# A change to a kernel

A Trainium2 kernel in raw Bass. Each change is traced through the code before it is run; then its result is given, and at the end why.

## The inputs

From the reference program:

~~~python
kernel_name = 'mk_decoder_preln_d2_seqx_r8_9e7971'
~~~

The reference program's inputs, by name, type and shape:

~~~text
x: float32 [4, 512, 128]
ctx_1024: float32 [4, 77, 128]
L0_attn_qkv_w: float32 [128, 384]
L0_attn_qkv_b: float32 [384]
L0_attn_qn_scale: float32 [8]
L0_attn_qn_bias: float32 [8]
L0_attn_kn_scale: float32 [8]
L0_attn_kn_bias: float32 [8]
L0_attn_ttt_gate: float32 [128, 512]
L0_attn_ttt_val: float32 [128, 512]
L0_attn_ttt_proj: float32 [512, 128]
L0_attn_proj_w: float32 [128, 128]
L0_attn_proj_b: float32 [128]
L0_xattn_Wq: float32 [128, 128]
L0_xattn_bq: float32 [128]
L0_xattn_Wk: float32 [128, 128]
L0_xattn_bk: float32 [128]
L0_xattn_Wv: float32 [128, 128]
L0_xattn_bv: float32 [128]
L0_xattn_Wo: float32 [128, 128]
L0_xattn_bo: float32 [128]
L0_ffn_w_up: float32 [512, 128]
L0_ffn_w_down: float32 [128, 512]
L1_attn_Wc: float32 [1280, 128]
L1_attn_bc: float32 [1280]
L1_attn_Wo: float32 [128, 1024]
L1_attn_bo: float32 [128]
L1_xattn_Wq: float32 [128, 512]
L1_xattn_Wkv: float32 [128, 1024]
L1_xattn_Wout: float32 [512, 128]
L1_xattn_gm: float32 [128]
L1_xattn_bm: float32 [128]
L1_xattn_gl: float32 [128]
L1_xattn_bl: float32 [128]
L1_ffn_Wq: float32 [16, 128, 8]
L1_ffn_Wk: float32 [16, 128, 8]
L1_ffn_Wv: float32 [16, 128, 8]
L1_ffn_gate_W: float32 [128, 8]
L1_ffn_W1: float32 [8, 128, 512]
L1_ffn_b1: float32 [8, 512]
L1_ffn_W2: float32 [8, 512, 128]
L1_ffn_b2: float32 [8, 128]
L1_ffn_ln1_g: float32 [128]
L1_ffn_ln1_b: float32 [128]
L1_ffn_ln2_g: float32 [128]
L1_ffn_ln2_b: float32 [128]
~~~

## The kernel

This version passes the check below. Parts that the changes do not touch are left out, as marked.

~~~python
import numpy as np
import concourse.bass as bass
from concourse import mybir
from contextlib import ExitStack
F32 = mybir.dt.float32
BF16 = mybir.dt.bfloat16
F32R = mybir.dt.float32r
U32 = mybir.dt.uint32
ALU = mybir.AluOpType
ACT = mybir.ActivationFunctionType
AX = mybir.AxisListType
BATCH, SEQ, D = 4, 512, 128
P = 128
QT = SEQ // P
TILES = BATCH * QT
CTX = 77
HEADS, HD = 16, 8
PAIRS = 8
GROUPS, LANE = 4, 32
# ... lines 20 to 23 left out
VD = 64
XH, XD = 8, 64
XK = SEQ + CTX
# ... lines 27 to 30 left out
def decoder_kernel(nc, x, ctx_1024, qkv_w, qkv_b, qn_scale, qn_bias, kn_scale, kn_bias, ttt_gate, ttt_val,
# ... lines 32 to 35 left out
    with stack:
# ... lines 37 to 41 left out
        ident = sb("ident", [P, P])
# ... lines 43 to 83 left out
        OTA = sb("OTA", [P, 4096])
        with nc.sbuf_tensor("QSTACK", [P, PAIRS, SEQ], F32R) as QSTACK:
            pass
        KMA = sb("KMA", [P, 8 * XK])
# ... lines 88 to 90 left out
        PB = sb("PB", [P, 2, XK])
        YN = sb("YN", [P, QT, D])
        Y2 = sb("Y2", [P, QT, D])
        YT = sb("YT", [P, SEQ])
# ... lines 95 to 128 left out
        biasraw = PB[:, :, :].rearrange("p r n -> p (r n)")[:, 0:1024]
# ... lines 130 to 173 left out
        PSUM = stack.enter_context(nc.psum_tensor("PSUM", [P, 8, 512], F32))
        def bank(i, n=512):
            return PSUM[:, i, 0:n]
# ... lines 177 to 209 left out
            prep.append((srcs, dst, rows, after))
        group([vrow[:, :]], V[:, :], NVEC, None)
        group([w0raw[:, i, :] for i in range(4)], W0T[:, :, :])
        group([ttt_tile for ttt_tile in (proj[:, m, :] for m in range(M))], projT)
        group([wcraw[:, i * P:(i + 1) * P] for i in range(0, 4)], WcT[:, 0:512])
        group([wcraw[:, i * P:(i + 1) * P] for i in range(4, 8)], WcT[:, 512:1024])
        group([wcraw[:, i * P:(i + 1) * P] for i in range(8, 10)], WcT[:, 1024:1280])
        group([wo1raw[:, i * P:(i + 1) * P] for i in range(0, 4)], Wo1T[:, 0:4, :])
        group([wo1raw[:, i * P:(i + 1) * P] for i in range(4, 8)], Wo1T[:, 4:8, :])
        group([ctxraw[0:CTX, b, :] for b in range(BATCH)], CT_all[:, :, :], CTX)
        group([ctxn[0:CTX, b, :] for b in range(BATCH)], CN_all[:, :, :], CTX, "ctx")
        group([ternq[:, 0, i * P:(i + 1) * P] for i in range(4)], upT[:, :], P, "tern")
        group([ternq[:, 1, i * P:(i + 1) * P] for i in range(4)], downT[:, :, :], P, "tern")
        NPREP = len(prep)
        NLN = 7
        NTR = 6
        s_zero, s_brow = sem("value_pads_zero"), sem("value_bias_ready")
        s_ctx = sem("context_row_ready")
        s_bT, s_bTs = sem("rows_transposed"), sem("rows_T_ready")
        s_pow, s_powd = sem("square_sums_ready"), sem("roots_ready")
        s_rowdone = sem("row_done")
        (s_scores, s_max, s_exp, s_cmoved, s_turned, s_moved, s_values, s_outs) = (
            sem(w) for w in ("scores_ready", "maxima_ready", "exp_ready", "context_probs_T_ready", "probs_turned",
# ... lines 233 to 242 stand in the diff
                self.row, self.causal, self.opening = row, causal, opening.split()
                self.query_tiles = ((3,), (2, 0), (1,)) if causal else tuple((t,) for t in range(QT))
                self.key_chunks = ((0,), (1,), (2, 3)) if causal else tuple((c,) for c in range(QT))
                self.units = len(self.key_chunks)
            def tiles(self, b, k):
                return b * (4 + 3) * PAIRS + self.row * 4 * PAIRS + k
            def stacks(self, b, s):
                return (2 * b + self.row) * PAIRS + s
            def groups(self, b, v):
                return b * 12 + (8 if self.causal else 0) + v
            def width(self, t):
                return (t + 1) * P if self.causal else SEQ
            def first(self, c):
                return c * P if self.causal else 0
            def probsT(self, s, c):
                if self.causal:
                    col = self.key_column(c)
                    return self.unit_probsT(s, min(c, 2))[:, :, col:col + SEQ - c * P]
                at = (4 * s + c) % 7 * 1024
                return PTA[:, at:at + 1024].rearrange("p (e q) -> p e q", e=2)
            def unit_probsT(self, s, i):
                if not self.causal:
                    return self.probsT(s, i)
                at, w = (s % 3) * 2560 + (0, 1024, 1792)[i], (512, 384, 384)[i]
                return PTA[:, at:at + 2 * w].rearrange("p (e q) -> p e q", e=2)
# ... lines 268 to 279 left out
        def paired_tensor(pe, b, a, value, finish, project_values=None):
            T = nc.tensor
            def pick(i):
                keys, s0 = i % 2 == 0, 2 * (i // 2)
                pe.wait_ge(m_parts, 4 * (2 * b + a.row) + (2 if keys else 4))
                if i >= 2:
                    pe.wait_ge(m_stacked, a.stacks(b, i - 1))
                weights, parts = (PICKK, 2) if keys else (PICKQ, 0)
                shift = 2 if keys else 1
                for j in range(2):
                    at = P * (s0 + j)
                    T.matmul(bank(2 + 2 * (i % 2) + j), weights[:, at + shift:at + shift + P], PARTS[:, parts, :],
                             start=True, stop=False)
                    last = T.matmul(bank(2 + 2 * (i % 2) + j), weights[:, at:at + P], PARTS[:, parts + 1, :],
                                    start=False, stop=True)
                last.then_inc(m_picked, 1)
            def scores(n):
                s, i = n // a.units, n % a.units
                k = a.score_bank(n)
                if a.causal:
                    if i == 0 or n == 5:
                        pe.wait_ge(m_stacked, a.stacks(b, PAIRS if n == 5 else 2 * (s // 2) + 2))
                    if n >= 6:
                        pe.wait_ge(m_exp, a.tiles(b, n - 5))
                    elif n:
                        pe.wait_ge(m_max, a.tiles(b, min(n, 4)))
                else:
                    if i == 0 or n == 6:
                        pe.wait_ge(m_stacked, a.stacks(b, PAIRS if n == 6 else 2 * (s // 2) + 2))
                    if n:
                        pe.wait_ge(m_max, a.tiles(b, n if n < 6 else n - 1))
                for t in a.query_tiles[i]:
                    at, w = a.query_column(t), a.width(t)
                    for e in range(2):
                        rows = slice(64 * e, 64 * e + 64)
                        last = T.matmul(PSUM[:, k + e, at:at + w], QSTACK[rows, s, t * P:(t + 1) * P], KSTACK[rows, s, 0:w],
                                        start=True, stop=not a.causal)
                    if a.causal:
                        for keep, mask in ((ident_bf, causal_bf), (ident_sw, causal_sw)):
                            for e in range(2):
                                rows = slice(64 * e, 64 * e + 64)
                                last = T.matmul(PSUM[:, k + e, at + t * P:at + (t + 1) * P], keep[rows, :], mask[rows, :],
                                                start=False, stop=mask is causal_sw)
                last.then_inc(m_scores, 1)
            def turn_maxima(s):
                if s == 0 and not a.causal:
                    pe.wait_ge(s_d_vs, b * 8 + 8)
                pe.wait_ge(m_split, a.stacks(b, s + 1))
                if s >= 3 and not a.causal:
                    pe.wait_ge(m_inv, b * PAIRS + s - 2)
                elif s >= 1:
                    pe.wait_ge(m_rows, a.stacks(b, s))
# ... lines 332 to 336 left out
                last.then_inc(m_turned, 1)
            def scores_T(s, i):
                k = a.units * s + i
                if i == 0:
                    pe.wait_ge(m_rows, a.stacks(b, s + 1))
                if a.causal:
                    if k == 0:
                        pe.wait_ge(m_stacked, a.stacks(b, PAIRS))
                    elif k + 3 < a.units * PAIRS:
                        pe.wait_ge(m_max, a.tiles(b, k + 4))
                    else:
                        pe.wait_ge(m_exp, a.tiles(b, k - 2))
                elif k >= 1:
                    pe.wait_ge(m_exp, a.tiles(b, k))
                for c in a.key_chunks[i]:
                    at, w = a.key_column(c), SEQ - a.first(c)
                    for e in range(2):
                        rows = slice(64 * e, 64 * e + 64)
                        last = T.matmul(PSUM[:, a.scoresT_bank(k) + e, at:at + w], KSTACK[rows, s, c * P:(c + 1) * P],
                                        QSTACK[rows, s, a.first(c):SEQ], start=True, stop=True)
                last.then_inc(m_scoresT, 1)
            def sum_rows(k, src, start, stop):
                for e in range(2):
                    for t in range(QT):
                        last = T.matmul(PSUM[t * LANE:(t + 1) * LANE, k, 0:P], half_ones[:, 16 - 16 * e:48 - 16 * e],
                                        src(e)[:, t * P:(t + 1) * P], start=start and e == 0, stop=stop and e == 1)
                return last
            def sums(s):
                if s == PAIRS - 1:
                    for c in range(QT):
                        last = sum_rows(0, lambda e: a.probsT(s, c)[:, e, :], c == 0, c == QT - 1)
# ... lines 368 to 385 stand in the diff
                    scores(n)
            n = {"v": iter(range(8)), "p": iter(range(PAIRS)), "t": iter(range(7)), "x": iter(range(1))}
            for step in a.opening:
                {"v": project_values, "p": pick, "t": tile, "x": turn_maxima}[step](next(n[step]))
            if a.causal:
                for s in range(PAIRS):
                    ahead = 3 * s + 5
                    odd = s % 2 == 1
                    scores_T(s, 0)
                    tile(ahead)
                    if s and not odd:
                        value(s - 1, 1)
                    scores_T(s, 1)
                    tile(ahead + 1)
                    if s and not odd:
                        value(s - 1, 2)
                    if s + 1 < PAIRS:
                        turn_maxima(s + 1)
                    scores_T(s, 2)
                    tile(ahead + 2)
                    if odd:
                        value(s, 0)
                    elif s:
                        value(s - 1, 3)
                for c in range(1, QT):
                    value(PAIRS - 1, c)
                finish(0, 3)
                finish(3, 1)
                return
            for s in range(PAIRS):
                ahead = 4 * s + 7
                scores_T(s, 0)
                tile(ahead)
                if s:
                    value(s - 1, 3)
                scores_T(s, 1)
                tile(ahead + 1)
                value(s, 0)
                if s + 1 < PAIRS:
                    turn_maxima(s + 1)
# ... lines 426 to 433 stand in the diff
                if s:
                    sums(s - 1)
# ... lines 436 to 442 stand in the diff
        def paired_scalar(act, b, a, values=None):
            A = nc.scalar
            def stack_rows(i):
                keys, s0 = i % 2 == 0, 2 * (i // 2)
                act.wait_ge(m_picked, a.stacks(b, i + 1))
                k = 2 + 2 * (i % 2)
                if keys:
                    last = A.activation(KSTACK[:, s0:s0 + 2, :], PSUM[:, k:k + 2, :], ACT.Identity, bias=max_row[:, 0:1])
                else:
                    last = A.activation(QSTACK[:, s0:s0 + 2, :], PSUM[:, k:k + 2, :], ACT.Copy)
                last.then_inc(m_stacked, 1)
            def max_rows(s):
                act.wait_ge(m_turned, a.stacks(b, s + 1))
                for rows in (slice(0, P),) if a.causal else (slice(32, 64), slice(64, 96)):
                    last = A.activation(QSTACK[rows, s, :], PSUM[rows, 7, :], ACT.Copy)
                last.then_inc(m_rows, 1)
            def copy_out(v):
                act.wait_ge(m_values, a.groups(b, v + 1))
                A.activation(OT[:, v, :], bank(6), ACT.Copy).then_inc(m_outs, 1)
            n = {"v": iter(range(8)), "p": iter(range(PAIRS)), "x": iter(range(1))}
            for step in a.opening:
                if step in n:
                    {"v": values, "p": stack_rows, "x": max_rows}[step](next(n[step]))
            for s in range(PAIRS):
                for i in range(a.units):
                    k = a.units * s + i
                    act.wait_ge(m_scoresT, a.tiles(b, k + 1))
# ... lines 470 to 472 left out
                    elif k >= 7:
# ... lines 474 to 476 left out
                        else:
                            act.wait_ge(m_acc01, b * (PAIRS - 1) + s)
                    probs, at = a.unit_probsT(s, i), a.scoresT_bank(k)
                    A.activation(probs, PSUM[:, at:at + 2, 0:probs.shape[2]], ACT.Exp).then_inc(m_exp, 1)
                    if i == 0 and s and not a.causal:
                        copy_out(s - 1)
                    if i == 0 and s >= 3 and s % 2 and a.causal:
                        copy_out((s - 3) // 2)
                    if i == 1 and s + 1 < PAIRS:
                        max_rows(s + 1)
            copy_out(3 if a.causal else PAIRS - 1)
        def paired_vector(dve, b, a, values=None):
            Vv = nc.vector
            def maxima(n):
                s, i = n // a.units, n % a.units
                k = a.score_bank(n)
                dve.wait_ge(m_scores, a.tiles(b, n + 1))
                for t in a.query_tiles[i]:
                    at = a.query_column(t)
                    last = Vv.tensor_reduce(negmax[:, s % 2, t, :], PSUM[:, k:k + 2, at:at + a.width(t)], AX.X, ALU.max,
                                            negate=True)
                last.then_inc(m_max, 1)
            def split_maxima(s):
                parts = maxparts[:, s % 2, :, 32:96].rearrange("p t (e c) -> p t e c", e=2)
                dve.drain()
                Vv.tensor_copy(parts[:, :, :, 0], negmax[:, s % 2, :, :])
                dve.drain()
                Vv.tensor_tensor(parts[:, :, :, 1], negmax[:, s % 2, :, :], parts[:, :, :, 0].bitcast(F32), ALU.subtract)\
                    .then_inc(m_split, 1)
# ... lines 506 to 516 stand in the diff
                    if n % a.units == a.units - 1:
                        split_maxima(n // a.units)
            n = {"v": iter(range(8)), "t": iter(range(7))}
            for step in a.opening:
                if step in n:
                    {"v": values, "t": tile}[step](next(n[step]))
            if a.causal:
                for n in range(5, a.units * PAIRS):
                    tile(n)
# ... lines 526 to 541 stand in the diff
            for s in range(PAIRS - 1):
                pool.wait_ge(m_exp, a.tiles(b, 4 * s + 2))
                if s >= 2:
                    pool.wait_ge(m_sums, b * PAIRS + s - 1)
                total = acc[s % 2].rearrange("p (e q) -> p e q", e=2)
                g.tensor_tensor(total, a.probsT(s, 0), a.probsT(s, 1), ALU.add).then_inc(m_acc01, 1)
                for c in (2, 3):
                    pool.wait_ge(m_exp, a.tiles(b, 4 * s + c + 1))
                    pool.drain()
                    last = g.tensor_tensor(total, total, a.probsT(s, c), ALU.add)
                last.then_inc(m_acc, 1)
            pool.drain()
        def triangles(pool, b, a):
            for s in range(PAIRS):
                for c in range(4):
                    pool.wait_ge(m_exp, a.tiles(b, 3 * s + min(c, 2) + 1))
                    nc.gpsimd.tensor_tensor(tri_turn[:, 4 * s + c:4 * s + c + 1], ones_col[:, :], ones_col[:, :], ALU.mult)
                    block = a.probsT(s, c)[:, :, 0:P]
                    nc.gpsimd.affine_select(out=block, in_=block, compare_op=ALU.is_ge, fill=0.0, base=0,
                                            pattern=[[0, 2], [1, P]], channel_multiplier=-1).then_inc(m_tri, 1)
            pool.drain()
        s_b_k, s_b_v, s_b_q, s_b_ks, s_b_vs, s_b_qs, s_b_km, s_b_o = (sem("x0_" + n) for n in (
            "k", "v", "q", "k_biased", "v_biased", "q_scaled", "k_masked", "out"))
        s_c_u, s_c_g, s_c_r1, s_c_T, s_c_Ts, s_c_o = (sem("ffn_" + n) for n in (
            "up", "gelu", "rms", "turned", "moved", "down"))
        s_d_q, s_d_qb, s_d_v, s_d_vx, s_d_vs, s_d_o = (sem("a1_" + n) for n in (
            "qk", "qk_biased", "v", "v_sloped", "v_ready", "out"))
        s_e_q, s_e_qs, s_e_k, s_e_ks, s_e_v, s_e_vs, s_e_o = (sem("x1_" + n) for n in (
            "q", "q_ready", "k", "k_masked", "v", "v_ready", "out"))
        s_f_q, s_f_qs, s_f_v, s_f_vs, s_f_o, s_f_g, s_f_d, s_f_e, s_f_c, s_f_cT, s_f_cTs, s_f_b2 = (
            sem("f1_" + n) for n in ("qk", "qk_ready", "v", "v_ready", "attn", "gate",
                                     "top_gap", "top_exp", "combine", "combine_turned", "combine_T", "b2"))
        s_f_h, s_f_hs, s_f_dn, s_f_acc = (sem("moe_" + n) for n in ("hidden", "relu", "down", "added"))
        PSF = PSUM[:, :, :].rearrange("p b n -> p (b n)")
        VP = VPA[:, :].rearrange("p (t h c) -> p t h c", t=QT, h=HEADS)
        QS = QXA[:, 0:512]
        Qraw = QXA[:, 512:1024]
        Kraw = QXA[:, 1024:1536]
        KT0 = QXA[:, 1536:2048]
        FT = Kraw
# ... lines 582 to 588 stand in the diff
        lanes = lambda ap: ap.rearrange("p (j g c) -> p j g c", j=4, g=4)
        xsums = rsums[:, :, :].rearrange("p t h -> p (t h)")[:, 0:UNITS]
        PTe = PTA[:, :].rearrange("p (r k q) -> p r k q", r=3, k=5)
        OT = OTA[:, :].rearrange("p (g q) -> p g q", q=SEQ)
        V1 = VA[:, :].rearrange("p (k n) -> p k n", k=QT)
        VX = VA[:, 0:2560].rearrange("p (k n) -> p k n", k=5)
        HC = VA[:, 0:2048].rearrange("p (t n) -> p t n", t=QT)
        HTC = PTA[:, 0:2048].rearrange("p (t n) -> p t n", t=QT)
        HE = PTA[:, 0:4096].rearrange("p (r m n) -> p r m n", r=2, m=M)
        QX = QXA[:, :].rearrange("p (g q) -> p g q", q=SEQ)
        ssq = sb("ssq", [P, 2, QT])
        root = sb("root", [P, 2, QT])
        logit = sb("logit", [P, QT, E])
        top = sb("top", [P, QT, E])
        topi = sb("topi", [P, QT, E], U32)
        topf = logit[:, :, :]
        comb = sb("comb", [P, QT, E])
        comb2 = rsums[:, :, 0:E]
        tw = rsums[:, :, E:E + 4]
        combT = QXA[0:E, 512:1024]
        GM, BM, GL, BL, BQ0, BK0, BCQ, BCK = range(8)
        B1C = 8
        QSC, QBI, KSC, KBI = range(40, 44)
        block = stack.enter_context(nc.Block())
# ... lines 613 to 639 left out
        def _(sp):
            def load(dst, src, s):
                sp.dma_start(dst, src).then_inc(s, 16)
            for i, w in enumerate((x0_Wq, x0_Wk, x0_Wv, x0_Wo)):
                load(w0raw[:, i, :], w, s_w0)
            load(proj, ttt_proj.rearrange("(m p) d -> p m d", p=P), s_w0)
            load(wcraw.rearrange("p (t d) -> p t d", d=D), a1_Wc.rearrange("(t p) d -> p t d", p=P), s_w0)
            load(wo1raw, a1_Wo, s_w0)
            load(ctxraw[0:CTX, :, :], ctx_1024.rearrange("b s d -> s b d"), s_w0)
            load(upraw.rearrange("p (t d) -> p t d", d=D), w_up.rearrange("(t p) d -> p t d", p=P), s_w0)
            load(downraw, w_down, s_w0)
            load(X[:, :, :], x.rearrange("b (t p) d -> p (b t) d", p=P), s_x)
            load(wqkv, qkv_w, s_wt)
            load(gate, ttt_gate, s_wt)
            load(val, ttt_val, s_wt)
            load(pw, proj_w, s_wt)
            load(bqkv, qkv_b.partition_broadcast(P), s_wt)
            load(bproj, proj_b.partition_broadcast(P), s_wt)
            load(kscale8, kn_scale.partition_broadcast(P), s_wt)
            load(kbias8, kn_bias.partition_broadcast(P), s_wt)
            for i, w in enumerate((x0_bv, x0_bo, a1_bo, f1_g1, f1_c1, f1_g2, f1_c2)):
                load(bc[:, i, :], w.partition_broadcast(P), s_wr)
            load(biasraw[96:128, :], a1_bc[256:1280].partition_broadcast(32), s_wr)
            load(Wq1[:, :], x1_Wq, s_wr)
            load(Wkv1[:, :], x1_Wkv, s_wr)
            load(Wout1[:, :, :], x1_Wout.rearrange("(m p) d -> p m d", p=P), s_wr)
            for i, w in enumerate((f1_Wq, f1_Wk, f1_Wv)):
                load(WF[:, i, :, :], w.rearrange("h d f -> d h f"), s_wr)
            load(gateW[:, :], f1_gate, s_wr)
            load(b2r[:, :], f1_b2, s_wr)
            load(W1[:, :, :], f1_W1.rearrange("e d f -> d e f"), s_wr)
            load(W2[:, :, :, :].rearrange("p e m d -> p (e m) d"), f1_W2.rearrange("e (m p) d -> p (e m) d", p=P), s_wr)
            sp.wait_ge(s_const, 1)
            for dst, src in ((ident_sw, ident_bf), (causal_sw, causal_bf)):
# ... lines 674 to 679 stand in the diff
            sp.wait_ge(s_out, 16 * BATCH)
        N_W0, N_WT, N_WR = 16 * 22, 16 * 8, 16 * 18
        @block.gpsimd
        def _(pool):
            g = nc.gpsimd
            g.memset(ident[:, :], 0.0)
            g.memset(ones[:, :], 1.0)
            g.memset(head_mask[:, :], 1.0)
            g.memset(half_mask[:, :], 0.0)
            g.memset(causal_bf[:, :], 0.0)
            g.memset(neg_half[:, :], -0.5)
            g.memset(pos_half[:, :], 0.5)
            g.memset(KM0[:, :, :], 0.0)
            g.memset(lane_max[:, :, :].bitcast(F32), 0.0)
            g.memset(ones_col[:, :], 1.0)
            g.memset(half_ones[:, :], 0.0)
            g.memset(maxparts[:, :, :, :].bitcast(F32), 0.0)
            g.iota(iota_i[:, :], pattern=[[1, E]], base=0, channel_multiplier=0)
            pool.drain()
            g.tensor_copy(iota8[:, :], iota_i[:, :])
            g.memset(half_mask[0:64, 0:1], 1.0)
            g.memset(half_ones[:, 16:32], 1.0)
            pool.drain()
            g.memset(half_mask[64:128, 1:2], 1.0)
            pool.drain()
            g.affine_select(out=ident[:, :], in_=ident[:, :], compare_op=ALU.not_equal, fill=1.0, base=0,
# ... lines 706 to 711 left out
            g.tensor_copy(ident_r[:, :], ident[:, :])
            g.tensor_tensor(max_row[:, 0:1], ident[:, 32:33], ident[:, 33:34], ALU.add)
            g.tensor_tensor(max_row[:, 1:2], ident[:, 64:65], ident[:, 65:66], ALU.add)
# ... lines 715 to 717 left out
            g.tensor_tensor(max_row[:, 1:2], ident[:, 96:97], ident[:, 97:98], ALU.add)
            pool.drain()
            g.tensor_copy(bias_rows[:, :], max_row[:, 1:2].to_broadcast([P, P]))
# ... lines 721 to 723 left out
            g.tensor_copy(ident_bf[:, :], ident[:, :]).then_inc(s_const, 1)
# ... lines 725 to 727 left out
            def chunk(c, more):
# ... lines 729 to 731 left out
                g.tensor_tensor(kraw, qkvs[:, :, 1, :], kscale.unsqueeze(1).to_broadcast([P, QT, D]), ALU.mult)
                pool.drain()
                g.tensor_tensor(Kn[:, bass.ds(c * QT, QT), :], kraw, kbias.unsqueeze(1).to_broadcast([P, QT, D]), ALU.add)\
# ... lines 735 to 762 left out
            for i in range(2):
                for e in range(2):
                    rows = slice(96 * e, 96 * e + LANE)
                    g.affine_select(out=pq[:, :, rows], in_=pq[:, :, rows], compare_op=ALU.not_equal, fill=1.0,
                                    base=1 + 2 * i - LANE * e, pattern=[[-64, PAIRS], [-1, LANE]], channel_multiplier=4)
                    g.affine_select(out=pk[:, :, rows], in_=pk[:, :, rows], compare_op=ALU.not_equal, fill=1.0,
                                    base=2 + i - LANE * e, pattern=[[-64, PAIRS], [-1, LANE]], channel_multiplier=4)
# ... lines 770 to 781 left out
            g.tensor_tensor(biasraw[tail, :], biasraw[tail, :], ident[tail, 97:98].to_broadcast([32, 1024]), ALU.mult)
            g.tensor_tensor(BROW[tail, :], BROW[tail, :].bitcast(F32), ident[tail, 96:97].to_broadcast([32, 1024]), ALU.mult)
# ... lines 784 to 808 left out
        def _(pe):
# ... lines 810 to 814 left out
            for i, (srcs, dst, rows, after) in enumerate(prep):
# ... lines 816 to 821 left out
                for j, s in enumerate(srcs):
                    last = T.transpose(PSUM[:, i % 7, j * rows:(j + 1) * rows], s, ident[0:rows, 0:rows])
# ... lines 824 to 826 left out
            def turn_inputs(c):
                for j in range(QT):
                    pe.wait_ge(n_in.done, c * QT + (j + 1))
                    last = T.transpose(PSUM[:, 0, j * P:(j + 1) * P], YN[:, j, :], ident[:, :])
                last.then_inc(s_yT, 1)
            def chunk(c, more, first=False):
                pe.wait_ge(s_yTs, c + 1)
                for j in range(QT):
                    T.matmul(PSUM[:, 1 + j, 0:384], YT[:, j * P:(j + 1) * P], wqkv, start=True, stop=True)\
# ... lines 836 to 840 left out
                for w in range(2):
                    pe.wait_ge(s_qk, c + 1)
                    for j in range(QT):
                        last = T.transpose(PSUM[:, 5 + w, j * P:(j + 1) * P], qkvs[:, j, w, :], ident[:, :])
# ... lines 845 to 852 left out
            with pe.Fori(0, STEPS) as step:
# ... lines 854 to 861 left out
                for t in range(TILES):
                    n, par = step * TILES + t, t % 2
                    pe.wait_ge(s_h, n + 1)
                    for m in range(M):
                        last = T.transpose(PSUM[:, 2, m * P:(m + 1) * P], hh[par][:, m * P:(m + 1) * P], ident[:, :])
# ... lines 867 to 877 left out
                    T.transpose(PSUM[:, 3, 128:256], dp, ident[:, :]).then_inc(s_dpT, 1)
# ... lines 879 to 884 left out
                for i in range(3):
                    pe.wait_ge(s_x0, step * 3 + i + 1)
                    for m in range(M):
                        last = T.transpose(PSUM[:, 1 + i, m * P:(m + 1) * P], nx[i][:, m * P:(m + 1) * P], ident[:, :])
# ... lines 889 to 968 left out
            def turn_tiles(src, norm=None):
                for j in range(QT):
                    if norm is not None:
                        pe.wait_ge(n_b.done, QT * (norm - 1) + (j + 1))
                    last = T.transpose(PSUM[:, 7, j * P:(j + 1) * P], src[:, j, :], ident[:, :])
# ... lines 974 to 984 left out
            quads = [slice(LANE * g, LANE * (g + 1)) for g in range(GROUPS)]
# ... lines 986 to 1005 left out
            for b in range(BATCH):
# ... lines 1007 to 1011 left out
                def project(dst, n, weights, s):
                    for j in range(QT):
                        for k in range(n):
                            last = T.matmul(PSUM[:, dst, j * P:(j + 1) * P], OT[:, k, j * P:(j + 1) * P], weights[:, k, :],
# ... lines 1016 to 1020 left out
                def lane_maxima(j):
                    for g, rows in enumerate(quads):
                        last = T.matmul(bank(4 - 4 * (j % 2) + g), lane_rows[rows, j:j + 1].to_broadcast([LANE, P]),
# ... lines 1024 to 1038 left out
                for j in range(4):
                    pe.wait_ge(s_x_exp, X0 + b * 4 + max(j + 1, 3))
                    for g in range(GROUPS):
                        last = T.matmul(PSUM[g * LANE:(g + 1) * LANE, 4 + j, :], VP[0:CTX, 0, 4 * g + j, :], PT0[j][:, g, :],
                                        start=True, stop=True)
                    last.then_inc(s_x_v, 1)
                for t in range(QT):
                    for j in range(4):
                        if t == 0:
                            pe.wait_ge(s_x_vs, X0 + b * 4 + j + 1)
                        last = T.transpose(PSUM[:, t, j * P:(j + 1) * P], OT[:, j, t * P:(t + 1) * P], ident[:, :])
                    last.then_inc(s_x_T, 1)
                for t in range(QT):
                    pe.wait_ge(s_x_n, X0 + b * QT + t + 1)
                    last = T.transpose(PSUM[:, 4, t * P:(t + 1) * P], Y2[:, t, :], ident[:, :])
# ... lines 1054 to 1060 left out
                for t in range(QT):
                    T.matmul(bank(t), YT[:, t * P:(t + 1) * P], upT[:, :], start=True, stop=True).then_inc(s_c_u, 1)
                for t in range(QT):
# ... lines 1064 to 1066 left out
                    for m in range(M):
                        last = T.transpose(PSUM[:, 4 + t % 2, m * P:(m + 1) * P], HC[:, t, m * P:(m + 1) * P], ident[:, :])
# ... lines 1069 to 1076 left out
                T.matmul(bank(1), WcT[:, P:2 * P], YT[:, :], start=True, stop=True).then_inc(s_d_q, 1)
                T.matmul(bank(0), WcT[:, 0:P], YT[:, :], start=True, stop=True).then_inc(s_d_q, 1)
                def project_values(n):
                    if n >= 2:
                        pe.wait_ge(s_d_vs, b * 8 + n - 1)
                    T.matmul(bank(6 + n % 2), YT[:, (n // 2) * P:(n // 2 + 1) * P],
# ... lines 1083 to 1085 left out
                def value(s, c):
                    if s == 0 and c == 0:
                        pe.wait_ge(s_d_vs, b * 8 + 8)
                    pe.wait_ge(m_exp, full.tiles(b, 4 * s + c + 1))
                    if c == 0 and s:
                        pe.wait_ge(m_outs, full.groups(b, s))
                    for e in range(2):
                        h = 2 * s + e
                        last = T.matmul(PSUM[e * VD:(e + 1) * VD, 6, :], V1[:, c, h * VD:(h + 1) * VD],
# ... lines 1095 to 1097 left out
                def finish(first, n):
                    if first == 0:
                        pe.wait_ge(m_max, full.tiles(b, 4 * PAIRS))
                    for s in range(first, first + n):
                        pe.wait_ge(m_norm, b * PAIRS + s + 1)
                        for j in range(QT):
                            last = T.matmul(bank(2 + j, D), OT[:, s, j * P:(j + 1) * P], Wo1T[:, s, :],
# ... lines 1105 to 1109 left out
                for p in range(4):
                    T.matmul(bank(p), Wq1[:, p * P:(p + 1) * P], YT[:, :], start=True, stop=True).then_inc(s_e_q, 1)
                for p in range(4):
# ... lines 1113 to 1115 left out
                    T.matmul(bank(kb), Wkv1[:, p * P:(p + 1) * P], YT[:, :], start=True, stop=True)
                    T.matmul(bank(kb + 1, CTX), Wkv1[:, p * P:(p + 1) * P], CN[:, :], start=True, stop=True)\
                        .then_inc(s_e_k, 1)
                for c in range(5):
                    if c < 4:
                        pe.wait_ge(s_e_qs, b * 4 + c + 1)
                        T.matmul(bank(c), YT[:, c * P:(c + 1) * P], Wkv1[:, 512:1024], start=True, stop=True)\
# ... lines 1123 to 1129 left out
                def score(i):
                    h, t, sb_ = i // 4, i % 4, 2 * (i % 2)
                    T.matmul(bank(sb_), QX[:, h // 2, t * P:(t + 1) * P], KM8[:, h, 0:SEQ], start=True, stop=True)
                    return T.matmul(bank(sb_ + 1, CTX), QX[:, h // 2, t * P:(t + 1) * P], KM8[:, h, SEQ:XK],
                                    start=True, stop=True)
                def turn(k):
# ... lines 1136 to 1139 left out
                    for c in range(4):
                        T.transpose(PSUM[:, 4 + k % 2, c * P:(c + 1) * P], PBX[k % 3][:, c * P:(c + 1) * P], ident[:, :])
                    if h and t == 0:
                        pe.wait_ge(s_cmoved, b * 8 + h)
                    T.transpose(PSUM[0:CTX, 7, t * P:(t + 1) * P], PBX[k % 3][:, SEQ:XK], ident[:, :]).then_inc(s_turned, 1)
# ... lines 1145 to 1157 left out
                def spread_inverse(v):
                    pe.wait_ge(s_xi, b * 4 + v + 1)
                    pe.wait_ge(s_outs, b * 4 + v + 1)
                    for t in range(QT):
                        for e in range(2):
                            last = T.matmul(PSUM[e * XD:(e + 1) * XD, 6, t * P:(t + 1) * P],
                                            inv[:, 4 * e + t:4 * e + t + 1].to_broadcast([P, XD]), ident[:, :], start=True, stop=True)
                    last.then_inc(s_xsp, 1)
                def project_pairs(first, n):
                    for v in range(first, first + n):
                        for j in range(QT):
                            last = T.matmul(bank(j, D), OT[:, v, j * P:(j + 1) * P], Wout1[:, v, :], start=(v == 0), stop=(v == 3))
                    if first + n == 4:
                        last.then_inc(s_e_o, 1)
                for i in range(UNITS + 2):
# ... lines 1173 to 1179 left out
                    v, at = divmod(k - XG, XG)
                    if v >= 0:
                        for c in {1: (0, 1), 2: (2, 3), 3: (4,)}.get(at, ()):
                            value(v, c)
                        if at == 5:
# ... lines 1185 to 1194 left out
                for i in (1, 0):
                    T.matmul(bank(i), WF[:, i, :, :].rearrange("p h d -> p (h d)"), YT[:, :], start=True, stop=True)\
                        .then_inc(s_f_q, 1)
                for c in range(QT):
                    last = T.matmul(PSUM[:, 6, c * P:(c + 1) * P], YT[:, c * P:(c + 1) * P],
                                    WF[:, 2, :, :].rearrange("p h d -> p (h d)"), start=True, stop=True)
                last.then_inc(s_f_v, 1)
                def value(s, c):
# ... lines 1203 to 1207 left out
                    for lane in range(4):
                        st_, h = s - 1 + lane // 2, 2 * (s - 1) + lane
                        last = T.matmul(PSUM[lane * LANE:(lane + 1) * LANE, 6, c * P:SEQ], VP[:, c, h, :],
# ... lines 1211 to 1213 left out
                def finish(first, n):
                    if first == 0:
                        pe.wait_ge(m_exp, causal.tiles(b, 3 * PAIRS))
                    for g in range(first, first + n):
                        pe.wait_ge(m_outs, causal.groups(b, g + 1))
                        for j in range(QT):
                            last = T.transpose(PSUM[:, 2 + j, g * P:(g + 1) * P], OT[:, g, j * P:(j + 1) * P], ident[:, :])
# ... lines 1221 to 1224 left out
                for t in range(QT):
                    last = T.matmul(PSUM[:, 6, t * E:(t + 1) * E], YT[:, t * P:(t + 1) * P], gateW[:, :],
                                    start=True, stop=True)
                last.then_inc(s_f_g, 1)
                def up(e):
                    for m in range(M):
                        if e >= 1:
                            pe.wait_ge(s_f_hs, (b * E + e - 1) * M + m + 1)
                        T.matmul(bank(m), W1[:, e, m * P:(m + 1) * P], YT[:, :], start=True, stop=True).then_inc(s_f_h, 1)
# ... lines 1234 to 1245 left out
                for t in range(QT):
                    last = T.transpose(PSUM[0:E, 7, t * P:(t + 1) * P], comb[:, t, :], ident[:, :])
# ... lines 1248 to 1272 left out
        def _(act):
            A = nc.scalar
            def load(dst, src, s):
                act.dma_start(dst, src).then_inc(s, 16)
            for i, w in enumerate((x1_gm, x1_bm, x1_gl, x1_bl, x0_bq, x0_bk)):
                load(vrow[i:i + 1, :], w.rearrange("(o d) -> o d", o=1), s_w0)
            load(vrow[6:8, :], a1_bc[0:256].rearrange("(o d) -> o d", o=2), s_w0)
            load(vrow[8:40, :], f1_b1.rearrange("e (m d) -> (e m) d", d=D), s_w0)
            for i, w in enumerate((qn_scale, qn_bias, kn_scale, kn_bias)):
                load(vrow[40 + i:41 + i, :].rearrange("o (h d) -> o h d", d=HD),
                     w.rearrange("(o d) -> o d", o=1).unsqueeze(1).to_broadcast([1, HEADS, HD]), s_w0)
# ... lines 1284 to 1296 left out
            A.activation(aI, ident[:, :], ACT.Copy, scale=NS_A)
            def copy_inputs(c):
                act.wait_ge(s_yT, c + 1)
                A.activation(YT[:, :], bank(0), ACT.Copy).then_inc(s_yTs, 1)
            def chunk(c, more):
# ... lines 1302 to 1306 left out
                A.activation(QTall[:, bass.ds(c * SEQ, SEQ)], bank(5), ACT.Identity, scale=V[:, QSC:QSC + 1],
                             bias=V[:, QBI:QBI + 1]).then_inc(s_qkTs, 1)
                act.wait_ge(s_qkT, 2 * c + 2)
                A.activation(KTall[:, bass.ds(c * SEQ, SEQ)], bank(6), ACT.Identity, scale=V[:, KSC:KSC + 1],
# ... lines 1311 to 1377 left out
            for b in range(BATCH):
                trs = iter(range(2, NTR + 2))
                def rows_T(scale=None, bias=None):
                    act.wait_ge(s_bT, b * NTR + next(trs))
                    if scale is None:
                        A.activation(YT[:, :], bank(7), ACT.Copy).then_inc(s_bTs, 1)
                    else:
                        A.activation(YT[:, :], bank(7), ACT.Identity, scale=scale, bias=bias).then_inc(s_bTs, 1)
# ... lines 1386 to 1405 left out
                def values(n):
# ... lines 1407 to 1409 left out
                paired_scalar(act, b, full, values)
# ... lines 1411 to 1418 left out
                def exp(i):
# ... lines 1420 to 1422 left out
                    at = 1024 * (i % 2)
                    A.activation(PBX[i % 3][:, 0:XK], PSF[:, at:at + XK], ACT.Exp, bias=nmax[:, 0, i % 3:i % 3 + 1],
# ... lines 1425 to 1434 left out
                for i in range(UNITS + 2):
                    if i < UNITS:
                        exp(i)
# ... lines 1438 to 1470 left out
        def _(dve):
# ... lines 1472 to 1496 left out
            for dst, src in ((kscale, kscale8), (kbias, kbias8)):
                Vv.tensor_copy(dst.rearrange("p (h d) -> p h d", d=HD), src.unsqueeze(1).to_broadcast([P, HEADS, HD]))
            def norm_inputs(c):
                ln_vector(dve, n_in, c + 1, [X[:, bass.ds(c * QT + j, 1), :].rearrange("p o d -> p (o d)") for j in range(QT)],
                          [YN[:, j, :] for j in range(QT)])
            def chunk(c, more, first=False):
# ... lines 1503 to 1508 left out
                for j in range(QT):
                    dve.wait_ge(s_qkv, c * QT + (j + 1))
                    Vv.tensor_tensor(qkvs[:, j, :, :].rearrange("p w d -> p (w d)"), PSUM[:, 1 + j, 0:256], bqkv[:, 0:256], ALU.add)
                    Vv.tensor_tensor(Vn[:, bass.ds(c * QT + j, 1), :].rearrange("p o d -> p (o d)"), PSUM[:, 1 + j, 256:384],
# ... lines 1513 to 1521 left out
                Vv.reciprocal(normw[:, 0:128], normw[:, 128:256])
                dve.drain()
                Vv.tensor_tensor(g3, g3, normw[:, 0:128].unsqueeze(2).to_broadcast([P, P, HD]), ALU.mult).then_inc(s_qk, 1)
# ... lines 1525 to 1530 left out
            with dve.Fori(0, STEPS) as step:
# ... lines 1532 to 1567 left out
                Vv.reciprocal(sm[:, 12:15], sm[:, 8:11])
# ... lines 1569 to 1599 left out
            def add_out(c):
                dve.wait_ge(s_fy, c + 1)
                xs = X[:, c * QT:(c + 1) * QT, :]
                Vv.tensor_tensor(Y2[:, :, :], PSUM[:, 5, :].rearrange("p (t d) -> p t d", d=D),
                                 bproj.unsqueeze(1).to_broadcast([P, QT, D]), ALU.add)
# ... lines 1605 to 1623 left out
            def context_masked(n):
                dve.wait_ge(s_b_ks, n + 1)
                Vv.tensor_tensor(KM0[:, :, 0:CTX], KT0[:, 0:CTX].unsqueeze(1).to_broadcast([P, GROUPS, CTX]),
                                 lane_mask[:, :].unsqueeze(2).to_broadcast([P, GROUPS, CTX]), ALU.mult).then_inc(s_b_km, 1)
# ... lines 1628 to 1645 left out
            Vv.tensor_reduce(rsums[:, 0, 0:4], ident[:, :].rearrange("p (g j c) -> p j g c", g=4, c=2)[:, 0:4, :, :],
# ... lines 1647 to 1656 left out
            for b in range(BATCH):
# ... lines 1658 to 1666 left out
                def rows(i):
                    return bc[:, i, :].unsqueeze(1).to_broadcast([P, QT, D])
                def tok(n):
                    return bank(n).rearrange("p (t d) -> p t d", d=D)
                def split(i, raw):
                    Vv.tensor_copy(PARTS[:, 2 * i, :], raw).then_inc(m_parts, 1)
                    dve.drain()
                    Vv.tensor_tensor(PARTS[:, 2 * i + 1, :], raw, PARTS[:, 2 * i, :].bitcast(F32), ALU.subtract)\
                        .then_inc(m_parts, 1)
                Vv.tensor_tensor(xs, xs, rows(BO0), ALU.add)
                for j in range(4):
                    dve.wait_ge(s_x_v, X0 + b * 4 + j + 1)
                    Vv.tensor_copy(OT[:, j, :], bank(4 + j)).then_inc(s_x_vs, 1)
                for t in range(QT):
                    dve.wait_ge(s_x_T, X0 + b * QT + t + 1)
                    inverse = rsums[:, t, :].rearrange("p (g j) -> p j g", g=4)
                    Vv.reciprocal(inverse, lanes(PSUM[:, t, :])[:, :, :, HD])
                    dve.drain()
                    Vv.tensor_tensor(Y2[:, t, :].rearrange("p (g j d) -> p j g d", g=4, j=4), lanes(PSUM[:, t, :])[:, :, :, 0:HD],
                                     inverse.unsqueeze(3).to_broadcast([P, 4, GROUPS, HD]), ALU.mult).then_inc(s_x_n, 1)
# ... lines 1687 to 1697 left out
                Vv.reciprocal(root[:, 0, :], root[:, 0, :]).then_inc(s_c_r1, 1)
# ... lines 1699 to 1706 left out
                Vv.reciprocal(root[:, 1, :], root[:, 1, :])
# ... lines 1708 to 1717 left out
                def values(n):
# ... lines 1719 to 1721 left out
                paired_vector(dve, b, full, values)
# ... lines 1723 to 1730 left out
                for p in range(4):
                    dve.wait_ge(s_e_k, b * 4 + p + 1)
                    kb = 512 * (4 + 2 * (p % 2))
                    for e in range(2):
                        last = Vv.tensor_scalar(KM8[:, 2 * p + e, 0:XK], PSF[:, kb:kb + XK], half_mask[:, e:e + 1], None, ALU.mult)
                    last.then_inc(s_e_ks, 1)
                def invert_sums(v):
# ... lines 1738 to 1740 left out
                    Vv.reciprocal(inv, xsums[:, XG * v:XG * (v + 1)]).then_inc(s_xi, 1)
                def copy_values(v):
                    dve.wait_ge(s_values, b * 4 + v + 1)
                    Vv.tensor_copy(OT[:, v, :], bank(6)).then_inc(s_outs, 1)
                def normalise(v):
                    dve.wait_ge(s_xsp, b * 4 + v + 1)
                    Vv.tensor_tensor(OT[:, v, :], OT[:, v, :], bank(6), ALU.mult).then_inc(s_xn, 1)
                for i in range(UNITS):
                    dve.wait_ge(s_scores, b * UNITS + i + 1)
                    at = 1024 * (i % 2)
                    Vv.tensor_reduce(nmax[:, 0, i % 3:i % 3 + 1], PSF[:, at:at + XK], AX.X, ALU.max, negate=True).then_inc(s_max, 1)
                    v, at = divmod(i - XG, XG)
                    if v >= 0:
                        if at == 3:
                            invert_sums(v)
                        if at == 5:
                            copy_values(v)
                        if at == 7:
                            normalise(v)
                invert_sums(3)
                copy_values(3)
                normalise(3)
# ... lines 1763 to 1774 left out
                Vv.reciprocal(rsums[:, :, :], PSUM[:, 2:6, :].rearrange("p t (h c) -> p t h c", c=LANE)[:, :, :, HD])
                dve.drain()
                for j in range(QT):
                    Vv.tensor_tensor(Y2[:, j, :].rearrange("p (h d) -> p h d", d=HD), bank(2 + j).rearrange("p (h c) -> p h c", c=LANE)[:, :, 0:HD],
                                     rsums[:, j, :].unsqueeze(2).to_broadcast([P, HEADS, HD]), ALU.mult)
# ... lines 1780 to 1803 left out
                Vv.reciprocal(tw[:, 2, :], tw[:, 2, :])
# ... lines 1805 to 1865 left out
~~~

## The check

Each version is built for the chip and then run in the instruction-level simulator with its race detector on. The run must end, and the outputs must be finite and agree with the reference within bounds. A version can fail by a data race, a semaphore race, a deadlock, NaN or inf, wrong values, a read of memory that it has not written, or a refusal by the build. The simulator fills memory that was never written with NaN and refuses most reads of bytes that still belong to an earlier tile.

## Change 1, to the kernel above

~~~diff
--- before.py
+++ after.py
@@ -233,10 +233,10 @@
                              "probs_T_ready", "values_ready", "values_copied"))
         UNITS, XG = 4 * 8, 8
         s_xi, s_xsp, s_xn = (sem("x1_" + n) for n in ("sums_inverted", "spread", "values_normalised"))
-        (m_parts, m_picked, m_stacked, m_scores, m_max, m_split, m_turned, m_rows, m_scoresT, m_exp, m_acc01,
+        (m_parts, m_picked, m_stacked, m_scores, m_max, m_split, m_turned, m_rows, m_scoresT, m_exp, m_acc01, m_replica,
          m_acc, m_sums, m_inv, m_spread, m_norm, m_values, m_outs) = (sem("m_" + w) for w in (
             "parts", "picked", "stacked", "scores", "max", "max_split", "max_turned", "max_rows", "scores_T",
-            "exp", "sum01", "sum0123", "sums", "inverted", "spread", "normalised", "values", "values_copied"))
+            "exp", "sum01", "replicated", "sum0123", "sums", "inverted", "spread", "normalised", "values", "values_copied"))
         m_tri = sem("m_triangle_cleared")
         class Paired:
             def __init__(self, row, causal, opening):
@@ -368,18 +368,15 @@
                 else:
                     pe.wait_ge(m_acc, b * (PAIRS - 1) + s + 1)
                     pe.wait_ge(m_rows, a.stacks(b, min(s + 3, PAIRS)))
-                    if s:
-                        pe.wait_ge(m_norm, b * PAIRS + s)
                     last = sum_rows(7, lambda e: acc[s % 2][:, e * SEQ:(e + 1) * SEQ], True, True)
                 last.then_inc(m_sums, 1)
             def spread(s):
                 pe.wait_ge(m_inv, b * PAIRS + s + 1)
-                pe.wait_ge(m_rows, a.stacks(b, min(s + 4, PAIRS)))
                 for t in range(QT):
                     for e in range(2):
                         at = t * LANE + 16 * e
-                        last = T.matmul(PSUM[e * VD:(e + 1) * VD, 1 if s == PAIRS - 1 else 7, t * P:(t + 1) * P],
-                                        ident[:, at:at + 1].to_broadcast([P, VD]), inv_pair[s % 2], start=True, stop=True)
+                        last = T.matmul(PSUM[e * VD:(e + 1) * VD, 7, t * P:(t + 1) * P],
+                                        ident[:, at:at + 1].to_broadcast([P, VD]), inverses, start=True, stop=True)
                 last.then_inc(m_spread, 1)
             def tile(n):
                 if n < a.units * PAIRS:
@@ -426,8 +423,6 @@
                 scores_T(s, 2)
                 tile(ahead + 2)
                 value(s, 1)
-                if s >= 2:
-                    spread(s - 2)
                 scores_T(s, 3)
                 tile(ahead + 3)
                 value(s, 2)
@@ -436,7 +431,6 @@
             value(PAIRS - 1, 3)
             pe.wait_ge(m_max, a.tiles(b, a.units * PAIRS))
             sums(PAIRS - 1)
-            spread(PAIRS - 2)
             finish(0, 6)
             spread(PAIRS - 1)
             finish(6, 2)
@@ -506,11 +500,16 @@
             def invert(s):
                 dve.wait_ge(m_sums, b * PAIRS + s + 1)
                 k = 0 if s == PAIRS - 1 else 7
-                Vv.reciprocal(inv_pair[s % 2], PSUM[:, k, 0:P]).then_inc(m_inv, 1)
+                Vv.reciprocal(inverses, PSUM[:, k, 0:P]).then_inc(m_inv, 1)
             def normalise(s):
                 dve.wait_ge(m_outs, a.groups(b, s + 1))
-                dve.wait_ge(m_spread, b * PAIRS + s + 1)
-                Vv.tensor_tensor(OT[:, s, :], OT[:, s, :], bank(1 if s == PAIRS - 1 else 7), ALU.mult).then_inc(m_norm, 1)
+                if s == PAIRS - 1:
+                    dve.wait_ge(m_spread, b + 1)
+                    factors = bank(7)
+                else:
+                    dve.wait_ge(m_replica, 8 * 16 * (b * (PAIRS - 1) + s + 1))
+                    factors = inv_rows
+                Vv.tensor_tensor(OT[:, s, :], OT[:, s, :], factors, ALU.mult).then_inc(m_norm, 1)
             def tile(n):
                 if n < a.units * PAIRS:
                     maxima(n)
@@ -526,16 +525,14 @@
                 return
             for s in range(PAIRS):
                 ahead = 4 * s + 7
-                tile(ahead)
-                tile(ahead + 1)
-                tile(ahead + 2)
+                for i in range(a.units):
+                    tile(ahead + i)
                 if s >= 2:
                     normalise(s - 2)
-                tile(ahead + 3)
                 if s:
                     invert(s - 1)
+            normalise(PAIRS - 2)
             invert(PAIRS - 1)
-            normalise(PAIRS - 2)
             normalise(PAIRS - 1)
         def paired_pool(pool, b, a):
             g = nc.gpsimd
@@ -582,7 +579,8 @@
         acc = [QXA[:, 0:1024], QXA[:, 1024:2048]]
         PBX = [PB[:, 0, :], PB[:, 1, :], VA[:, 2560:2560 + XK]]
         inv = rinv[:, :, :].rearrange("p a b -> p (a b)")
-        inv_pair = [PB[:, i, 0:P] for i in range(2)]
+        inverses = PB[:, 0, 0:P]
+        inv_rows = YT[:, :]
         KM8 = KMA[:, :].rearrange("p (h k) -> p h k", h=8)
         PT0 = [PTA[0:CTX, 2048 * j:2048 * (j + 1)].rearrange("p (g q) -> p g q", g=4) for j in range(3)]
         PT0.append(VA[0:CTX, 0:2048].rearrange("p (g q) -> p g q", g=4))
@@ -674,6 +672,16 @@
                 for first in (0, 64):
                     load(dst[first:first + 64, :], src[64 - first:128 - first, :], s_swap)
             for b in range(BATCH):
+                for s in range(PAIRS - 1):
+                    sp.wait_ge(m_inv, b * PAIRS + s + 1)
+                    if s:
+                        sp.wait_ge(m_norm, b * PAIRS + s)
+                    for e in range(2):
+                        for t in range(QT):
+                            at = t * LANE + 16 * e
+                            row = inverses[at:at + 1, :]
+                            load(inv_rows[e * VD:(e + 1) * VD, t * P:(t + 1) * P],
+                                 bass.AP(row.tensor, row.offset, [[2 * XK, 1], [0, VD], [1, P]]), m_replica)
                 sp.wait_ge(s_rowdone, b + 1)
                 sp.dma_start(out[bass.ds(b, 1), :, :].rearrange("o (t p) d -> p (o t) d", p=P),
                              X[:, bass.ds(b * QT, QT), :]).then_inc(s_out, 16)
~~~

### Trace

1. Hunks in order.
   - Semaphore list: adds `m_replica`, with a matching name.
   - `sums`: drops the `m_norm` wait before writing PSUM bank 7.
   - `spread`: drops an `m_rows` wait, always targets bank 7, and reads `inverses`.
   - PE loop: drops `spread(s - 2)`. Tail: drops `spread(PAIRS - 2)`, leaving only `spread(7)`.
   - `invert` writes the single buffer `inverses`. `normalise` takes its factors from `inv_rows` (s = 0..6) or bank 7 (s = 7).
   - Vector loop: all four tiles come first, then `normalise(s - 2)`, then `invert(s - 1)`. The tail becomes normalise 6, invert 7, normalise 7.
   - Aliases: `inverses = PB[:, 0, 0:P]`, `inv_rows = YT[:, :]`.
   - SP: per batch, 7 rounds of 8 DMAs from `inverses` to `inv_rows`.

2. Semaphore counts. Each round is 2 * 4 = 8 loads of 16, so 128. `normalise(s)` waits for `8 * 16 * (b * (PAIRS - 1) + s + 1)`: 128 at b=0 s=0, 896 at b=0 s=6, 1024 at b=1 s=0. Could a later round's early increments meet an earlier wait? Round s is issued only after `sp.wait_ge(m_norm, b * PAIRS + s)`, hence after `normalise(s-1)` passed its own wait. Across batches `s_rowdone` and the next `m_inv` intervene. The total is full only when all eight DMAs have landed. `m_spread` now gets one increment per batch, and the wait is `b + 1`. Both agree.

3. Is `inverses` overwritten under a DMA's read? DVE order is invert 0 (s=1); normalise 0, invert 1 (s=2); a middle trip s=4: normalise 2, invert 3; s=7: normalise 5, invert 6; then normalise 6, invert 7. `normalise(s-2)` waits for round s-2 to land, so its reads are finished before `invert(s-1)` writes. `invert(7)` follows round 6 the same way. `spread(7)` reads after `m_inv` reaches 8b+8, and `normalise(7)` waits for it. One buffer suffices.

4. Is `inv_rows` safe on YT? Round 0 waits `m_inv` 8b+1, which follows `sums(0)` on PE. `project_values` reads YT in the opening, earlier on PE, and matmuls complete in program order. Round s is held behind `normalise(s-1)`. `finish` waits `m_norm` for each s before the output that the next row norm needs, so the next ACT write of YT is behind `normalise(6)`. Closed.

5. The DMA operand. `PB` has row length 2*XK, so `[[2 * XK, 1], [0, VD], [1, P]]` takes one partition in dim 0, repeats it 64 times and reads 128 elements. Later dims stay inside the row; the Trainium skill's DMA page permits a repeated source. Destination slices are 64 partitions by 128 columns, each named once. Source rows are `at = 32t + 16e`, the lanes that the old `ident[:, at:at + 1]` selected, so the values match. `PB` and `YT` both come from `sb` with no dtype given, so no cast appears. The source has three dims against the destination's two with equal element counts; the builder's view of that is not printed.

6. Cycles. PE `turn_maxima(4)` in trip 3 needs `m_inv` 8b+2, which is `invert(1)`. DVE reaches it in trip 2 after tiles 15..18, which PE issues in trip 2, and after `normalise(0)`, which needs `copy_out(0)` from ACT trip 1 and round 0. Round 0 needs only `invert(0)`. At the end, `finish(0, 6)` needs `normalise(5)`, which needs round 5 and `m_outs` 8b+6; neither waits for `finish`. No cycle.

7. Bank 7, first trips. `sums(s')` for s' < 7 writes bank 7 columns 0:P, and `invert(s')` reads them on DVE. With the `m_norm` wait gone, what holds `sums(s')` behind `invert(s'-1)`? In PE trip s, `turn_maxima(s + 1)` precedes `sums(s - 1)` and waits `m_inv, b * PAIRS + s - 2` with its own argument s+1, which is 8b + s - 1, so inverts 0..s-2 are done. Trip 2: `turn_maxima(3)` needs 8b+1, `invert(0)`, before `sums(1)`. Trip 4: 8b+3, `invert(2)`, before `sums(3)`. Trip 6: `turn_maxima(7)` needs 8b+5, `invert(4)`, before `sums(5)`. The `m_rows` wait in `sums` covers the ACT reads of bank 7. These trips close.

8. Bank 7, last trip, s = 7. `if s + 1 < PAIRS:` is false, so there is no `turn_maxima(8)` and no `m_inv` wait. `sums(6)` writes bank 7 and must follow `invert(5)`, which DVE issues in its trip 6 after tile 31 and `normalise(4)`. PE's printed waits after `sums(5)` are:
   - `scores_T(7, i)`: `m_rows`, and `m_exp` up to tile 31;
   - `value(6, 3)` and `value(7, 0..2)`: `m_exp`, and `m_outs` 8b... through `full.groups(b, 7)`;
   - `tile(35..38)`: nothing, as n is at least 32;
   - `sums(6)`: `m_acc` for 7 sums, `m_rows` for 8 stacks.

9. Could one of these carry `invert(5)` indirectly? `m_exp`, `m_rows` and `m_outs` are raised by ACT, whose printed waits are `m_scoresT`, `m_turned`, `m_values` and `m_acc01`. `m_acc` is raised by Pool, which waits `m_exp` and, at s=6, `m_sums` 8b+5, a PE count from `sums(4)`. `m_max` and `m_split` for the last tile come from DVE before `normalise(4)` and `invert(5)`. The ACT lines 470 to 476 are partly left out; the printed part is a probability-slot wait, and no shown line there names `m_inv`. So nothing printed orders the read.

10. What the old code had: `sums(6)` waited `m_norm` 8b+6, which is `normalise(5)`, after `invert(5)`. The removed line was the one that closed trip 7. The wait `m_max` for 32 tiles comes after `sums(6)`, and names a tile before `invert(5)` anyway. DVE is also held longer now: `normalise(4)` stands in front of `invert(5)` and waits for eight DMAs, each with about 2 µs of fixed cost. PE's write and DVE's read are then the same bytes of the same bank with no order, which the Trainium skill's PSUM page counts as a collision between engines if they overlap.

11. Remaining places. `spread(7)` writes bank 7 after `m_inv` 8b+8, behind `invert(6)` and `invert(7)`; `normalise(7)` reads it after `m_spread`. `finish(0, 6)` uses banks 2 to 5. `sums(7)` uses bank 0, as before. These are ordered.

12. Weighing: the replica path, its counts and its aliases hold. The DMA's dim mismatch is a small build risk. The fault is in bank 7 at trip 7: `sums(6)` on PE against `invert(5)` on DVE, unordered in every batch. With the race detector on, a data race is the forecast; wrong values would follow only if the write in fact came early.

Verdict before the run: it fails with a data race (chance of passing: 13 in 100).

### Result

The version failed with a data race.

~~~text
PsumBankConflict: PSUM bank conflict (core 0): PE WRITE(PSUM) and the earlier DVE READ(PSUM) both use PSUM bank 7, partitions 0-31, and nothing orders them: the earlier instruction is DVE instruction #636 and engine PE is only synchronized with DVE instructions through #634.
Prior Instruction I-14261 : DVE Reciprocal wait:S[m_sums]>=6 out=[dt.float32@PB_set:[[1178, 128], [1, 128]]] in=[dt.float32@PSUM_set+3584:[[4096, 128], [1, 128]]]  update:S[m_inverted]++1
Current Instruction I-2963 :  PE Matmult wait:S[m_max_rows]>=8 out=[dt.float32@PSUM_set+3584:[[4096, 32], [1, 128]]] in=[dt.float32@QXA_set:[[2048, 128], [1, 128]], dt.float32@half_ones_set+16:[[48, 128], [1, 32]]] start_tensor_calc=True stop_tensor_calc=False tile_size=(128, 32) tile_position=(0, 0) 
~~~

## Trying a fix

Steps 8 to 10 found it. `m_sums` >= 6 marks `invert(5)`, DVE #636; the PE write with `m_rows` >= 8 from the start of QXA is `sums(6)`. PE knows DVE only through #634. A repair can hold bank 7 behind `invert(s - 1)`; `sums` itself covers every trip.

~~~diff
--- before.py
+++ after.py
@@ -369,4 +369,6 @@
                     pe.wait_ge(m_acc, b * (PAIRS - 1) + s + 1)
                     pe.wait_ge(m_rows, a.stacks(b, min(s + 3, PAIRS)))
+                    if s:
+                        pe.wait_ge(m_inv, b * PAIRS + s)
                     last = sum_rows(7, lambda e: acc[s % 2][:, e * SEQ:(e + 1) * SEQ], True, True)
                 last.then_inc(m_sums, 1)
~~~

For `sums(6)` the new wait is `m_inv` 8b+6, the increment of `invert(5)`, so the bank 7 read is over. No cycle arises: `invert(5)` needs `sums(5)`, tiles PE issued by trip 6, `normalise(4)` and replica round 4, none behind `sums(6)`. Earlier trips already held this order. The remaining risk is a fault first shown at `spread(7)`, at round 6 or in the next batch's use of `YT` in left-out lines; it looks small. Chance of passing: 88 in 100.

The patched version passed the check.

The pass confirms that the `m_inv` wait leaves no reported conflict and that the check finds no second fault; the patched version was not run on a chip. The patch cures the fault. On earlier trips `turn_maxima` had already ordered the read, so new order falls only on `sums(6)`, which can no longer overlap `invert(5)`. The replica path and the late `spread(7)` stay. The printed code shows no other place to mend.

## Why change 1 failed

The message gives the rule: two engines that use one PSUM bank on the same partitions must be ordered. Before the change two lines protected `sums(6)`: its own `m_norm` wait, 8b+6, for `normalise(5)`, which DVE issues after `invert(5)`, and `spread(5)` ahead of it, with a wait on `m_inv` 8b+6. A chip could meet this fault too: the Trainium skill's PSUM page counts an overlap as an error with wrong reads.

The trace in hindsight. The forecast was right, by the real cause. Steps 8 to 10 decided it. Step 10 is false in calling the removed line "the one that closed trip 7": the dropped `spread(5)`, with its wait on `m_inv` 8b+6 before `sums(6)`, closed it too, so the race needed both removals.

Step 8 is false in "`m_outs` 8b... through `full.groups(b, 7)`": `groups` returns `b * 12 + v` for the full pass, so the wait is 12b+7. Step 6 has the same slip: its "`m_outs` 8b+6" is 12b+6, which does not alter its conclusion. Step 9 is false in its list of ACT's "printed waits", which omits `m_picked` in `stack_rows`; PE raises that one, so the conclusion stands.

Step 9 rested partly on left-out ACT lines; the message settles that they give no order. Step 5's build doubt about three dims against two is settled: the failing version was built, and the patched version keeps that load and passed. Step 12's "every batch" is shown for batch 0 alone.

To carry over. When a wait, or a call that carries one, is removed because its named purpose moved elsewhere, check in the first, middle and last trips whether it also protected reuse of the same PSUM bank or another buffer, especially where the last trip skips an `if s + 1 < PAIRS:` step that carried the remaining wait.
